# A change to a kernel

A Trainium2 kernel in raw Bass. Each change is traced through the code before it is run; then its result is given, and at the end why.

## The inputs

From the reference program:

~~~python
kernel_name = 'mk_vit_tower_cls_d1_tok_img768_r4_4b7ce9'
~~~

The reference program's inputs, by name, type and shape:

~~~text
x: float32 [64, 3, 224, 224]
cls_tok: float32 [1, 1, 192]
L0_tok_W_lin: float32 [192, 768]
L0_tok_b_lin: float32 [192]
L0_tok_cls_token: float32 [1, 192]
L0_attn_w_qkv: float32 [576, 192]
L0_attn_w_proj: float32 [192, 192]
L0_attn_b_proj: float32 [192]
L0_ffn_w_in: float32 [1024, 192]
L0_ffn_g_in: float32 [192]
L0_ffn_w_out: float32 [192, 512]
L0_ffn_g_out: float32 [512]
~~~

## The kernel

This version passes the check below. Parts that the changes do not touch are left out, as marked.

~~~python
from contextlib import ExitStack
import numpy as np
import concourse.bass as bass
from concourse import mybir
ALU = mybir.AluOpType
ACT = mybir.ActivationFunctionType
F32 = mybir.dt.float32
F32R = mybir.dt.float32r
BF16 = mybir.dt.bfloat16
AX = mybir.AxisListType
IMGS = 64
GRID = 14
PATCHES = GRID * GRID
TOKENS = PATCHES + 2
TT = TOKENS // 2
TILE = 128
TILES = IMGS * TOKENS // TILE
KDIM = 768
KC = KDIM // 128
D = 192
DC = D // 2
HEADS = 12
DH = D // HEADS
GROUPS = 3
PAIRS = HEADS // 2
QK = 2 * D
FF = 512
FC = FF // 128
LN_EPS = 1e-5
NORM_EPS = 1e-6
EPS_Q = 1e-5
MAGIC = 12582912.0
BANK = 512
XSLOT = 3
XPLACES = XSLOT * TOKENS
BBUF = 3
TBUF = 4
HRING = 16
XRING = 5 * TOKENS
QRING = 4 * TOKENS
ORING = 8 * TILE
def first_image(i):
    return TILE * i // TOKENS
def final_image(i):
    return (TILE * i + TILE - 1) // TOKENS
def final_tile(b):
    return (TOKENS * b + TOKENS - 1) // TILE
def half_steps():
    top, turn, soft, out = [], [], [], []
    for b in range(IMGS):
        for g in range(GROUPS):
            top.append(max(top[-1] + 1 if top else 0, 2 * (final_tile(b) + 2) + 2))
        turn.append(top[-1])
        for g in range(GROUPS):
            soft.append(max(soft[-1] + 1 if soft else 0, turn[-1] + 1))
        out.append(soft[-1] + 2)
    return top, turn, soft, out
MAX_AT, NMAX_AT, EXP_AT, OUT_AT = half_steps()
VALUE_AT = [EXP_AT[GROUPS * b] - 1 for b in range(IMGS)]
def projection_steps():
    steps = []
    for i in range(TILES):
        steps.append(max(steps[-1] + 1 if steps else 0, (OUT_AT[final_image(i)] + 1) // 2))
    return steps
PROJ_AT = projection_steps()
STEPS = PROJ_AT[-1] + 7
def tile_at(s):
    return [s] if 0 <= s < TILES else []
def at(when, s):
    return [when.index(s)] if s in when else []
def token_runs(i):
    runs, p = [], 0
    while p < TILE:
        half, at = divmod((TILE * i + p) % TOKENS, TT)
        n = min(TILE - p, TT - at)
        runs.append((p, half, at, n))
        p += n
    return runs
def beyond(i):
    return max(0, TILE * i % XPLACES + TILE - XPLACES)
def pieces(at, size, ring):
    at %= ring
    n = min(size, ring - at)
    return [(at, 0, n)] + ([(0, n, size - n)] if n < size else [])
def copies(stretches, size, ring):
    return np.cumsum([len(pieces(size * n, size, ring)) for n in range(stretches)]).tolist()
X_COPIES = copies(TILES, TILE, XRING)
Q_COPIES = copies(TILES, TILE, QRING)
O_COPIES = copies(IMGS, TOKENS, ORING)
MARGINS = np.cumsum([beyond(i) > 2 for i in range(TILES)]).tolist()
def runs_loaded(i, ring):
    return sum(len(token_runs(n)) for n in range(i % ring, i + 1, ring))
def build(nc, ins, out):
    (x_d, wlin_d, bias_d, wqkv_d, wproj_d, bproj_d, win_d, wout_d, gin_d, gout_d,
     cos_d, sin_d, ident_d, onehot_d) = ins
    out_rows = out.rearrange("a n d -> (a n) d")
    with ExitStack() as ctx:
        def sb(name, shape, dt=F32):
            return ctx.enter_context(nc.sbuf_tensor(name, shape, dt))
        def pb(name, shape, dt=F32):
            return ctx.enter_context(nc.psum_tensor(name, shape, dt))
        def sem(name):
            return ctx.enter_context(nc.semaphore(name))
        wlin = sb("wlin", [128, KC, D])
        wqkv = sb("wqkv", [DC, 2, 3 * D])
        wproj = sb("wproj", [DC + 1, 2, D])
        win = sb("win", [DC, 2, 2 * FF])
        wout = sb("wout", [128, FC, D])
        winq = sb("winq", [DC, 2, 2 * FF], BF16)
        woutq = sb("woutq", [128, FC, D], BF16)
        gin = sb("gin", [128, D])
        gout = sb("gout", [128, FF])
        ident = sb("ident", [128, 128])
        onehotf = sb("onehotf", [128, GROUPS, TT])
        onehot = sb("onehot", [128, GROUPS, TT], F32R)
        ones = sb("ones", [128, 128])
        mhalf = sb("mhalf", [128, 1])
        wabs = sb("wabs", [128, 2])
        wmean = sb("wmean", [128, 2])
        wscale = sb("wscale", [128, 2])
        wstep = sb("wstep", [128, 2])
# ... lines 122 to 127 left out
        qk = sb("qk", [128, 2, QK])
        ropec = sb("ropec", [128, QK])
        ropes = sb("ropes", [128, QK])
        qkp = sb("qkp", [128, 2, 2 * HEADS, 2 * DH])
        qkT = sb("qkT", [128, 2 * GROUPS, QRING])
        qkTr = sb("qkTr", [128, 2 * GROUPS, QRING], F32R)
        nmax = sb("nmax", [TT, 2, 2, 128])
        nmaxT = sb("nmaxT", [128, TOKENS], F32R)
        vaug = sb("vaug", [TT, 2, 2, HEADS, 32])
        prob = sb("prob", [TT, 2, HEADS, TOKENS])
        osb = sb("osb", [128, 2, GROUPS, TOKENS])
        rden = sb("rden", [TT, 2, HEADS])
        on = sb("on", [TT, 2, D])
        onT = sb("onT", [DC + 1, 2, ORING])
        st1 = sb("st1", [128, TBUF, 6])
        mv1 = sb("mv1", [128, TBUF, 2])
# ... lines 144 to 176 left out
        score = pb("score", [128, 4, BANK])
        turn = pb("turn", [128, 4, BANK])
        loaded_embed = sem("loaded_embed")
        loaded_attn = sem("loaded_attn")
        loaded_ffn = sem("loaded_ffn")
        setup_pool = sem("setup_pool")
        setup_dve = sem("setup_dve")
# ... lines 184 to 203 left out
        qkT_copied = sem("qkT_copied")
        qkT_rounded = sem("qkT_rounded")
        maxin_ready = sem("maxin_ready")
        max_done = sem("max_done")
        nmaxT_ready = sem("nmaxT_ready")
        nmaxT_copied = sem("nmaxT_copied")
        st_ready = sem("st_ready")
        exp_done = sem("exp_done")
        v_ready = sem("v_ready")
        v_copied = sem("v_copied")
        pv_ready = sem("pv_ready")
        o_copied = sem("o_copied")
        oT_ready = sem("oT_ready")
# ... lines 217 to 238 left out
        qy = sem("qy")
        yr_ready = sem("yr_ready")
        yiT_ready = sem("yiT_ready")
        yiT_copied = sem("yiT_copied")
        ffout_ready = sem("ffout_ready")
        out_ready = sem("out_ready")
        SETUP_POOL = 6
        ATTN_LOADS = 16 * 8
        FFN_LOADS = 16 * 6
        SUM_STEP = 5
        bank_of = {}
        block = ctx.enter_context(nc.Block())
        @block.sync
        def _(sp):
            def load(b):
                if b >= XSLOT:
                    sp.wait_ge(embedded, final_tile(b - XSLOT) + 1)
                at = TOKENS * (b % XSLOT)
                sp.dma_start(xp[:, :, at + TOKENS - PATCHES:at + TOKENS], x_d[b, :, :, :])\
                    .then_inc(x_loaded[b % XSLOT], 16)
            def load_margin(i):
                if MARGINS[i] > 1:
                    sp.wait_ge(embedded, MARGINS.index(MARGINS[i] - 1) + 1)
                n = beyond(i) - (TOKENS - PATCHES)
                at = XPLACES + TOKENS - PATCHES
                sp.dma_start(xp[:, :, at:at + n], x_d[final_image(i), :, :, 0:n]).then_inc(margin_loaded, 16)
            def load_bias(i):
                if i >= BBUF:
                    sp.wait_ge(h_ready, i - BBUF + 1)
                for p, half, at, n in token_runs(i):
                    sp.dma_start(bias[p:p + n, i % BBUF, :], bias_d[at:at + n, half, :])\
                        .then_inc(bias_loaded[i % BBUF], 16)
            def load_rope(i):
                if i >= TBUF:
                    sp.wait_ge(rope_done, i - TBUF + 1)
                for p, half, at, n in token_runs(i):
                    for k, table in ((0, cos_d), (1, sin_d)):
                        sp.dma_start(rope[p:p + n, i % TBUF, k, :], table[at:at + n, half, D:D + DH])\
                            .then_inc(rope_loaded[i % TBUF], 16)
            def store(i):
                sp.wait_ge(out_ready, i + 1)
                if i >= TBUF:
                    sp.wait_ge(stored[i % TBUF], 16 * (i // TBUF))
                sp.dma_start(out_rows[TILE * i:TILE * (i + 1), :], h[:, i % HRING, :]).then_inc(stored[i % TBUF], 16)
            load(0)
            sp.dma_start(wlin[...], wlin_d).then_inc(loaded_embed, 16)
            load_bias(0)
            load(1)
            load_bias(1)
            for t, d in ((ident, ident_d), (wqkv, wqkv_d), (wproj[0:DC, :, :], wproj_d),
                         (wproj[DC:DC + 1, 1, :], bproj_d[0:1, :])):
                sp.dma_start(t[...], d).then_inc(loaded_attn, 16)
            for r in range(4):
                sp.dma_start(onehotf[32 * r:32 * r + GROUPS, :, :], onehot_d[0:GROUPS, 0:GROUPS, :])\
                    .then_inc(loaded_attn, 16)
            load_rope(0)
            load_rope(1)
            load(2)
            for t, d in ((win, win_d), (wout, wout_d)):
                sp.dma_start(t[...], d).then_inc(loaded_ffn, 16)
            for t, d in ((gin, gin_d), (gout, gout_d)):
                sp.dma_start(t[0:TT, :], d).then_inc(loaded_ffn, 16)
                sp.dma_start(t[TT:128, :], d[0:128 - TT, :]).then_inc(loaded_ffn, 16)
            for s in range(STEPS):
                for i in tile_at(s + 1):
                    if beyond(i) > TOKENS - PATCHES:
                        load_margin(i)
                    if i > 1:
                        load_bias(i)
                for b in range(IMGS - XSLOT):
                    if final_tile(b) == s - 1:
                        load(b + XSLOT)
                for i in tile_at(s):
                    if i > 1:
                        load_rope(i)
                for i in at(PROJ_AT, s - 6):
                    store(i)
            for p in range(TBUF):
                sp.wait_ge(stored[p], 16 * len(range(p, TILES, TBUF)))
        @block.tensor
        def _(pe):
            last_turn = [0] * 4
            freed_by = [None] * 4
            def take(use, size, freed, count):
                k = min(range(5 - size), key=lambda n: (max(last_turn[n:n + size]), sum(last_turn[n:n + size])))
                for n in range(k, k + size):
                    if freed_by[n] is not None:
                        pe.wait_ge(*freed_by[n])
                    freed_by[n] = (freed, count)
                    last_turn[n] = len(bank_of) + 1
                bank_of[use] = k
                return k
            def take_score(freed, count):
                if score_freed[0] is not None:
                    pe.wait_ge(*score_freed[0])
                score_freed[0] = (freed, count)
            score_freed = [None]
            def weight_sums():
                pe.wait_ge(setup_dve, 7)
                k = take("win", 1, weights_ready, 1)
                pe.matmul(turn[:, k, 0:1], ones[0:DC, :], wabs[0:DC, 0:1], start=True, stop=True).then_inc(wsum_ready, 1)
                k = take("wout", 1, weights_ready, 2)
                pe.matmul(turn[:, k, 0:1], ones[:, :], wabs[:, 1:2], start=True, stop=True).then_inc(wsum_ready, 1)
            def embed(i):
                if i == 0:
                    pe.wait_ge(loaded_embed, 16)
                    pe.wait_ge(x_zeroed, XSLOT + 1)
                for b in range(first_image(i), final_image(i) + 1):
# ... lines 347 to 351 left out
                for c in range(KC):
                    last = pe.matmul(turn[:, k, 0:D], xp[:, c, place:place + TILE], wlin[:, c, :],
                                     start=(c == 0), stop=(c == KC - 1))
                last.then_inc(embedded, 1)
            def transpose_xn(i):
                if i == 0:
                    pe.wait_ge(loaded_attn, ATTN_LOADS)
                pe.wait_ge(xn_ready, i + 1)
                k = take(("xnT", i), 1, xT_copied, X_COPIES[i])
                for c in range(2):
                    last = pe.transpose(turn[0:DC, k, c * TILE:(c + 1) * TILE], xn[:, i % 2, c * DC:(c + 1) * DC],
                                        ident[:, :])
                last.then_inc(xnT_ready, 1)
            def project_qk(i):
                pe.wait_ge(xT_copied, X_COPIES[i])
                k = take(("qk", i), 1, qk_copied, i + 1)
                place = TILE * i % XRING
                for c in range(2):
                    last = pe.matmul(turn[:, k, 0:QK], xT[:, c, place:place + TILE], wqkv[:, c, 0:QK],
                                     start=(c == 0), stop=(c == 1))
                last.then_inc(qk_ready, 1)
            def transpose_qk(i):
                pe.wait_ge(rope_done, i + 1)
                k = take(("qkT", i), 2, qkT_copied, Q_COPIES[i])
                for side in range(2):
                    for g in range(GROUPS):
                        head = side * HEADS + 4 * g
                        last = pe.transpose(turn[:, k + side, g * TILE:(g + 1) * TILE],
                                            qkp[:, i % 2, head:head + 4, :].rearrange("p h d -> p (h d)"),
                                            ident[:, :])
                last.then_inc(qkT_ready, 1)
            def max_scores(n):
                b, g = divmod(n, GROUPS)
                pe.wait_ge(qkT_rounded, Q_COPIES[final_tile(b)])
                take_score(max_done, n + 1)
                place = TOKENS * b % QRING
                for t in range(2):
                    for r in range(4):
                        rows = slice(32 * r, 32 * r + DH)
                        last = pe.matmul(score[0:TT, r, t * TOKENS:(t + 1) * TOKENS],
                                         qkTr[rows, g, place + t * TT:place + (t + 1) * TT],
                                         qkTr[rows, GROUPS + g, place:place + TOKENS], start=True, stop=True)
                last.then_inc(maxin_ready, 1)
            def transpose_max(b):
                pe.wait_ge(max_done, 3 * b + 3)
                k = take(("nmaxT", b), 1, nmaxT_copied, b + 1)
                for t in range(2):
                    last = pe.transpose(turn[:, k, t * TT:(t + 1) * TT], nmax[:, b % 2, t, :], ident[0:TT, 0:TT])
                last.then_inc(nmaxT_ready, 1)
            def exp_scores(n):
                b, g = divmod(n, GROUPS)
                if n == 0:
                    pe.wait_ge(setup_dve, 5)
                pe.wait_ge(nmaxT_copied, b + 1)
                pe.wait_ge(qkT_copied, Q_COPIES[final_tile(b)])
                take_score(exp_done, n + 1)
                place = TOKENS * b % QRING
                for t in range(2):
                    for r in range(4):
                        pe.matmul(score[0:TT, r, t * TOKENS:(t + 1) * TOKENS], onehot[32 * r:32 * r + GROUPS, g, :],
                                  nmaxT[32 * r:32 * r + GROUPS, :], start=True, stop=False)
                    for r in range(4):
                        rows = slice(32 * r, 32 * r + DH)
                        last = pe.matmul(score[0:TT, r, t * TOKENS:(t + 1) * TOKENS],
                                         qkT[rows, GROUPS + g, place + t * TT:place + (t + 1) * TT],
                                         qkT[rows, g, place:place + TOKENS], start=False, stop=True)
                last.then_inc(st_ready, 1)
            def project_v(b):
                pe.wait_ge(xT_copied, X_COPIES[final_tile(b)])
                k = take(("v", b), 1, v_copied, b + 1)
                place = TOKENS * b % XRING
                for t in range(2):
                    for c in range(2):
                        last = pe.matmul(turn[0:TT, k, t * D:(t + 1) * D], xT[:, c, place + t * TT:place + (t + 1) * TT],
                                         wqkv[:, c, QK:3 * D], start=(c == 0), stop=(c == 1))
                last.then_inc(v_ready, 1)
            def weigh_values(n):
                b, g = divmod(n, GROUPS)
                pe.wait_ge(exp_done, n + 1)
                pe.wait_ge(v_copied, b + 1)
                k = take(("pv", n), 1, o_copied, n + 1)
                for t in range(2):
                    for r in range(4):
                        hd = 4 * g + r
                        last = pe.matmul(turn[32 * r:32 * r + 32, k, 0:TOKENS], vaug[:, b % 2, t, hd, :],
                                         prob[:, t, hd, :], start=(t == 0), stop=(t == 1), skip_group_check=True)
                last.then_inc(pv_ready, 1)
            def transpose_o(b):
                pe.wait_ge(o_copied, 3 * b + 3)
                k = take(("oT", b), 2, on_ready, b + 1)
                for t in range(2):
                    for g in range(GROUPS):
                        last = pe.transpose(turn[0:TT, k + t, g * 128:(g + 1) * 128], osb[:, b % 2, g, t * TT:(t + 1) * TT],
                                            ident[:, :])
                last.then_inc(oT_ready, 1)
            def transpose_on(b):
                pe.wait_ge(on_ready, b + 1)
                k = take(("onT", b), 1, onT_copied, O_COPIES[b])
                for c in range(2):
                    for t in range(2):
                        lo = c * TOKENS + t * TT
                        last = pe.transpose(turn[0:DC, k, lo:lo + TT], on[:, t, c * DC:(c + 1) * DC], ident[0:TT, 0:TT])
                last.then_inc(onT_ready, 1)
            def project_out(i):
                pe.wait_ge(onT_copied, O_COPIES[final_image(i)])
                k = take(("proj", i), 1, h2_ready, i + 1)
                place = TILE * i % ORING
                pe.matmul(turn[:, k, 0:D], onT[0:DC, 0, place:place + TILE], wproj[0:DC, 0, :], start=True, stop=False)
                pe.matmul(turn[:, k, 0:D], onT[:, 1, place:place + TILE], wproj[:, 1, :], start=False, stop=True)\
                    .then_inc(proj_ready, 1)
            def transpose_xr(i):
                pe.wait_ge(xr_ready, i + 1)
                k = take(("xiT", i), 1, xiT_copied, i + 1)
                for c in range(2):
                    last = pe.transpose(turn[0:DC, k, c * TILE:(c + 1) * TILE], xr[:, i % 2, c * DC:(c + 1) * DC],
                                        ident[:, :])
                last.then_inc(xiT_ready, 1)
            def ffn_in(i):
                if i == 0:
                    pe.wait_ge(weights_ready, 3)
                pe.wait_ge(xiT_copied, i + 1)
                k = take(("ffin", i), 2, y_ready, i + 1)
                for half in range(2):
                    for c in range(2):
                        last = pe.matmul(turn[:, k + half, :], xiT[:, i % TBUF, c, :],
                                         winq[:, c, half * FF:(half + 1) * FF], start=(c == 0), stop=(c == 1))
                last.then_inc(ffin_ready, 1)
            def transpose_yr(i):
                pe.wait_ge(yr_ready, i + 1)
                k = take(("yiT", i), 1, yiT_copied, i + 1)
                for c in range(FC):
                    last = pe.transpose(turn[:, k, c * TILE:(c + 1) * TILE], yr[:, i % 2, c * 128:(c + 1) * 128],
                                        ident[:, :])
                last.then_inc(yiT_ready, 1)
            def ffn_out(i):
                if i == 0:
                    pe.wait_ge(weights_ready, 4)
                pe.wait_ge(yiT_copied, i + 1)
                k = take(("ffout", i), 1, out_ready, i + 1)
                for c in range(FC):
                    last = pe.matmul(turn[:, k, 0:D], yiT[:, i % 2, c, :], woutq[:, c, :],
                                     start=(c == 0), stop=(c == FC - 1))
                last.then_inc(ffout_ready, 1)
            pe.wait_ge(setup_pool, SETUP_POOL)
            pe.wait_ge(setup_dve, 1)
            for s in range(STEPS):
                if s == SUM_STEP + 1:
# ... lines 499 to 546 left out
        def _(act):
            def copy_xT(i):
                act.wait_ge(xnT_ready, i + 1)
                over = (TILE * (i + 1) - 1 - XRING) // TOKENS
                if over >= 0:
                    act.wait_ge(v_ready, over + 1)
                src = turn[0:DC, bank_of["xnT", i], 0:2 * TILE].rearrange("p (c n) -> p c n", c=2)
                place = TILE * i % XRING
                act.activation(xT[:, :, place:place + TILE], src, ACT.Copy).then_inc(xT_copied, 1)
                for place, lo, n in pieces(TILE * i, TILE, XRING)[1:]:
                    act.activation(xT[:, :, place:place + n], src[:, :, lo:lo + n], ACT.Copy).then_inc(xT_copied, 1)
            def copy_qk(i):
                act.wait_ge(qk_ready, i + 1)
                if i >= 2:
                    act.wait_ge(rope_parts, 2 * (i - 1))
                act.activation(qk[:, i % 2, :], turn[:, bank_of["qk", i], 0:QK], ACT.Copy).then_inc(qk_copied, 1)
            def copy_qkT(i):
                act.wait_ge(qkT_ready, i + 1)
                over = (TILE * (i + 1) - 1 - QRING) // TOKENS
                if over >= 0:
                    act.wait_ge(st_ready, 3 * over + 3)
                k = bank_of["qkT", i]
                src = turn[:, k:k + 2, 0:GROUPS * TILE].rearrange("p a (g n) -> p a g n", g=GROUPS)
                for place, lo, n in pieces(TILE * i, TILE, QRING):
                    act.activation(qkT[:, :, place:place + n].rearrange("p (a g) n -> p a g n", a=2),
                                   src[:, :, :, lo:lo + n], ACT.Copy).then_inc(qkT_copied, 1)
            def copy_maxT(b):
                act.wait_ge(nmaxT_ready, b + 1)
                act.activation(nmaxT[:, :], turn[:, bank_of["nmaxT", b], 0:TOKENS], ACT.Copy).then_inc(nmaxT_copied, 1)
            def exps(n):
                b, g = divmod(n, GROUPS)
                act.wait_ge(st_ready, n + 1)
                if b >= 1:
                    act.wait_ge(pv_ready, n - GROUPS + 1)
                act.activation(prob[:, :, 4 * g:4 * g + 4, :].rearrange("p t r n -> p r t n"),
                               score[0:TT, :, 0:2 * TOKENS].rearrange("p r (t n) -> p r t n", t=2), ACT.Exp,
                               scale=DH ** -0.5).then_inc(exp_done, 1)
            def copy_v(b):
                act.wait_ge(v_ready, b + 1)
                if b >= 2:
                    act.wait_ge(pv_ready, 3 * (b - 1))
                act.activation(vaug[:, b % 2, :, :, 0:DH],
                               turn[0:TT, bank_of["v", b], 0:2 * D].rearrange("p (t h d) -> p t h d", t=2, d=DH),
                               ACT.Copy).then_inc(v_copied, 1)
            def copy_o(n):
                b, g = divmod(n, GROUPS)
                act.wait_ge(pv_ready, n + 1)
                if b >= 2:
                    act.wait_ge(oT_ready, b - 1)
                act.activation(osb[:, b % 2, g, :], turn[:, bank_of["pv", n], 0:TOKENS], ACT.Copy).then_inc(o_copied, 1)
            def copy_onT(b):
                act.wait_ge(onT_ready, b + 1)
                over = (TOKENS * (b + 1) - 1 - ORING) // TILE
                if over >= 0:
                    act.wait_ge(proj_ready, over + 1)
                src = turn[0:DC, bank_of["onT", b], 0:2 * TOKENS].rearrange("p (c n) -> p c n", c=2)
                for place, lo, n in pieces(TOKENS * b, TOKENS, ORING):
                    act.activation(onT[0:DC, :, place:place + n], src[:, :, lo:lo + n], ACT.Copy)\
                        .then_inc(onT_copied, 1)
            def copy_xiT(i):
                act.wait_ge(xiT_ready, i + 1)
                if i >= TBUF:
                    act.wait_ge(ffin_ready, i - TBUF + 1)
                act.activation(xiT[:, i % TBUF, :, :], turn[0:DC, bank_of["xiT", i], 0:2 * TILE].rearrange("p (c n) -> p c n", c=2),
                               ACT.Copy, bias=-MAGIC).then_inc(xiT_copied, 1)
            def tanh_gate(i):
                act.wait_ge(ffin_ready, i + 1)
                act.wait_ge(qx, 4 * i + 4)
                if i >= 2:
                    act.wait_ge(ag_ready, i - 1)
                act.activation(th[:, i % 2, :], turn[:, bank_of["ffin", i] + 1, :], ACT.Tanh, scale=fxh[:, i % TBUF:i % TBUF + 1])\
                    .then_inc(tanh_ready, 1)
            def sum_squares(i):
                act.wait_ge(y_ready, i + 1)
                if i >= 1:
                    act.wait_ge(ss_ready, i)
                act.activation(junk[:, :], y[:, i % 2, :], ACT.Square, accum_out=ss[:, i % TBUF:i % TBUF + 1])\
                    .then_inc(ss_ready, 1)
            def round_x(i):
                act.wait_ge(qx, 4 * i + 4)
                if i >= 2:
                    act.wait_ge(xiT_ready, i - 1)
                act.activation(xr[:, i % 2, :], u[:, i % TBUF, :], ACT.Copy, scale=sx[:, i % TBUF:i % TBUF + 1],
                               bias=MAGIC).then_inc(xr_ready, 1)
            def round_y(i):
                act.wait_ge(qy, 4 * i + 4)
                if i >= 2:
                    act.wait_ge(yiT_ready, i - 1)
                act.activation(yr[:, i % 2, :], yg[:, i % 2, :], ACT.Copy, scale=sy[:, i % TBUF:i % TBUF + 1],
                               bias=MAGIC).then_inc(yr_ready, 1)
            def copy_yiT(i):
                act.wait_ge(yiT_ready, i + 1)
                if i >= 2:
                    act.wait_ge(ffout_ready, i - 1)
                act.activation(yiT[:, i % 2, :, :], turn[:, bank_of["yiT", i], :].rearrange("p (c n) -> p c n", c=FC), ACT.Copy,
                               bias=-MAGIC).then_inc(yiT_copied, 1)
            act.wait_ge(setup_pool, SETUP_POOL)
            for s in range(STEPS):
                for i in at(PROJ_AT, s - 5):
                    round_y(i)
                for i in tile_at(s - 1):
                    copy_xT(i)
                for b in at(OUT_AT, 2 * s - 1):
# ... lines 650 to 678 left out
                for b in at(OUT_AT, 2 * s):
                    copy_onT(b)
                for i in at(PROJ_AT, s - 2):
                    sum_squares(i)
        @block.vector
        def _(dve):
            def copy_onehot():
                dve.wait_ge(loaded_attn, ATTN_LOADS)
                for r in range(4):
                    rows = slice(32 * r, 32 * r + GROUPS)
                    dve.tensor_copy(onehot[rows, :, :], onehotf[rows, :, :]).then_inc(setup_dve, 1)
            def sum_weights():
                dve.wait_ge(loaded_ffn, FFN_LOADS)
                dve.tensor_reduce(wabs[0:DC, 0:1], win[:, :, :], AX.XY, ALU.add, apply_absolute_value=True)\
                    .then_inc(setup_dve, 1)
                dve.tensor_reduce(wabs[:, 1:2], wout[:, :, :], AX.XY, ALU.add, apply_absolute_value=True)\
                    .then_inc(setup_dve, 1)
            def scale_weights():
                dve.wait_ge(wsum_ready, 2)
                dve.tensor_scalar(wmean[:, 0:1], turn[:, bank_of["win"], 0:1], 1.0 / (2 * FF * D), EPS_Q, ALU.mult,
                                  ALU.max).then_inc(weights_ready, 1)
                dve.tensor_scalar(wmean[:, 1:2], turn[:, bank_of["wout"], 0:1], 1.0 / (FF * D), EPS_Q, ALU.mult,
                                  ALU.max).then_inc(weights_ready, 1)
                dve.wait_ge(weights_ready, 2)
                dve.reciprocal(wscale[:, :], wmean[:, :]).then_inc(setup_dve, 1)
                dve.tensor_scalar(wstep[:, 0:1], wmean[:, 0:1], 0.5, None, ALU.mult).then_inc(setup_dve, 1)
                dve.tensor_scalar(wstep[:, 1:2], wmean[:, 1:2], 1.0, None, ALU.mult).then_inc(setup_dve, 1)
                dve.wait_ge(setup_dve, 10)
                dve.tensor_scalar(win[:, :, :], win[:, :, :], wscale[0:DC, 0:1], MAGIC, ALU.mult, ALU.add)\
                    .then_inc(setup_dve, 1)
            def round_win():
                dve.wait_ge(setup_dve, 11)
                dve.tensor_scalar(win[:, :, :], win[:, :, :], MAGIC + 1.0, MAGIC - 1.0, ALU.min, ALU.max)\
                    .then_inc(setup_dve, 1)
                dve.wait_ge(setup_dve, 12)
                dve.tensor_scalar(winq[:, :, :], win[:, :, :], MAGIC, None, ALU.subtract).then_inc(weights_ready, 1)
            def round_wout():
                dve.tensor_scalar(wout[:, :, :], wout[:, :, :], wscale[:, 1:2], MAGIC, ALU.mult, ALU.add)\
                    .then_inc(setup_dve, 1)
                dve.wait_ge(setup_dve, 13)
                dve.tensor_scalar(wout[:, :, :], wout[:, :, :], MAGIC + 1.0, MAGIC - 1.0, ALU.min, ALU.max)\
                    .then_inc(setup_dve, 1)
                dve.wait_ge(setup_dve, 14)
                dve.tensor_scalar(woutq[:, :, :], wout[:, :, :], MAGIC, None, ALU.subtract).then_inc(weights_ready, 1)
            def add_bias(i):
                dve.wait_ge(embedded, i + 1)
                dve.wait_ge(bias_loaded[i % BBUF], 16 * runs_loaded(i, BBUF))
                if i >= HRING:
                    dve.wait_ge(stored[i % TBUF], 16 * ((i - HRING) // TBUF + 1))
                dve.tensor_tensor(h[:, i % HRING, :], turn[:, bank_of["embed", i], 0:D], bias[:, i % BBUF, :], ALU.add).then_inc(h_ready, 1)
            def stats(i, entered, st, mv, done):
                dve.wait_ge(entered, i + 1)
                dve.bn_stats(st[:, i % TBUF, :], h[:, i % HRING, :]).then_inc(done, 1)
                dve.wait_ge(done, 2 * i + 1)
                dve.bn_aggr(mv[:, i % TBUF, :], st[:, i % TBUF, :]).then_inc(done, 1)
            def row_max(n):
                b, g = divmod(n, GROUPS)
                dve.wait_ge(maxin_ready, n + 1)
                if b >= 2:
                    dve.wait_ge(nmaxT_ready, b - 1)
                dve.tensor_reduce(nmax[:, b % 2, :, :].rearrange("p t (r j) -> p r t j", r=4)[:, :, :, g],
                                  score[0:TT, :, 0:2 * TOKENS].rearrange("p r (t n) -> p r t n", t=2),
                                  AX.X, ALU.max, negate=True).then_inc(max_done, 1)
            def normalise(b):
                dve.wait_ge(oT_ready, b + 1)
                k = bank_of["oT", b]
                o = turn[0:TT, k:k + 2, 0:GROUPS * 128].rearrange("p t (h d) -> p t h d", d=32)
                dve.reciprocal(rden[:, :, :], o[:, :, :, DH]).then_inc(rden_ready, 1)
                dve.wait_ge(rden_ready, b + 1)
                if b >= 1:
                    dve.wait_ge(onT_ready, b)
                dve.tensor_tensor(on[:, :, :].rearrange("p t (h d) -> p t h d", d=DH), o[:, :, :, 0:DH],
                                  rden[:, :, :].unsqueeze(3).broadcast_to([TT, 2, HEADS, DH]),
                                  ALU.mult).then_inc(on_ready, 1)
            def residual(i):
                dve.wait_ge(proj_ready, i + 1)
                dve.tensor_tensor(h[:, i % HRING, :], turn[:, bank_of["proj", i], 0:D], h[:, i % HRING, :], ALU.add).then_inc(h2_ready, 1)
            def gain_x(i):
                dve.wait_ge(stats2, 2 * i + 2)
                if i >= TBUF:
                    dve.wait_ge(xr_ready, i - TBUF + 1)
                dve.scalar_tensor_tensor(out=u[:, i % TBUF, :], in0=h[:, i % HRING, :],
                                         scalar=mv2[:, i % TBUF, 0:1], in1=gin[:, :], op0=ALU.subtract,
                                         op1=ALU.mult).then_inc(u_ready, 1)
                dve.wait_ge(u_ready, i + 1)
                dve.tensor_reduce(amax[:, i % TBUF:i % TBUF + 1], u[:, i % TBUF, :], AX.X, ALU.max,
                                  apply_absolute_value=True).then_inc(amax_ready, 1)
            def quant_scalars(i, chain, top, norm, a, r, scale, step, unit):
                c = slice(i % TBUF, i % TBUF + 1)
                dve.tensor_scalar(a[:, c], top[:, c], norm[:, c], EPS_Q, ALU.mult, ALU.max).then_inc(chain, 1)
                dve.wait_ge(chain, 4 * i + 1)
                dve.reciprocal(r[:, c], a[:, c]).then_inc(chain, 1)
                dve.tensor_scalar(step[:, c], a[:, c], unit, 1.0 / 127.0, ALU.mult, ALU.mult).then_inc(chain, 1)
                dve.wait_ge(chain, 4 * i + 2)
                dve.tensor_scalar(scale[:, c], norm[:, c], r[:, c], 127.0, ALU.mult, ALU.mult).then_inc(chain, 1)
            def quant_x(i):
                dve.wait_ge(amax_ready, i + 1)
                dve.wait_ge(norm2, 2 * i + 2)
                if i >= TBUF:
                    dve.wait_ge(norm3, 5 * (i - TBUF) + 1)
                quant_scalars(i, qx, amax, rstd2, ax, rx, sx, fxh, wstep[:, 0:1])
            def gated(i):
                dve.wait_ge(tanh_ready, i + 1)
                dve.scalar_tensor_tensor(out=ag[:, i % 2, :], in0=th[:, i % 2, :], scalar=1.0, in1=turn[:, bank_of["ffin", i] + 1, :],
                                         op0=ALU.add, op1=ALU.mult).then_inc(ag_ready, 1)
                dve.wait_ge(ag_ready, i + 1)
                if i >= 2:
                    dve.wait_ge(ss_ready, i - 1)
                    dve.wait_ge(yg_ready, i - 1)
                dve.tensor_tensor(y[:, i % 2, :], ag[:, i % 2, :], turn[:, bank_of["ffin", i], :], ALU.mult).then_inc(y_ready, 1)
            def max_y(i):
                dve.wait_ge(yg_ready, i + 1)
                dve.tensor_reduce(amaxy[:, i % TBUF:i % TBUF + 1], yg[:, i % 2, :], AX.X, ALU.max,
                                  apply_absolute_value=True).then_inc(amaxy_ready, 1)
            def quant_y(i):
                dve.wait_ge(amaxy_ready, i + 1)
                dve.wait_ge(norm3, 5 * i + 5)
                quant_scalars(i, qy, amaxy, kap3, ay, ry, sy, fy, wstep[:, 1:2])
            def finish(i):
                dve.wait_ge(ffout_ready, i + 1)
                dve.wait_ge(qy, 4 * i + 4)
                dve.scalar_tensor_tensor(out=h[:, i % HRING, :], in0=turn[:, bank_of["ffout", i], 0:D],
                                         scalar=fy[:, i % TBUF:i % TBUF + 1], in1=h[:, i % HRING, :],
                                         op0=ALU.mult, op1=ALU.add).then_inc(out_ready, 1)
            for k in range(XSLOT + 1):
                dve.memset(xp[:, :, TOKENS * k:TOKENS * k + TOKENS - PATCHES], 0.0).then_inc(x_zeroed, 1)
            dve.memset(ones[:, :], 1.0).then_inc(setup_dve, 1)
            for s in range(STEPS):
                if s == 2:
                    copy_onehot()
                if s == SUM_STEP:
                    sum_weights()
                if s == SUM_STEP + 1:
                    scale_weights()
                if s == SUM_STEP + 2:
                    round_win()
# ... lines 815 to 841 left out
                for b in at(OUT_AT, 2 * s + 1):
                    normalise(b)
        @block.gpsimd
        def _(pool):
            pool.memset(vaug[:, :, :, :, DH + 1:32], 0.0).then_inc(setup_pool, 1)
            pool.memset(vaug[:, :, :, :, DH:DH + 1], 1.0).then_inc(setup_pool, 1)
            pool.memset(nmax[:, :, :, :], 0.0).then_inc(setup_pool, 1)
            pool.memset(qkp[:, :, :, DH:2 * DH], 0.0).then_inc(setup_pool, 1)
            pool.memset(mhalf[:, :], -0.5).then_inc(setup_pool, 1)
            pool.wait_ge(setup_pool, SETUP_POOL - 1)
            pool.memset(onT[DC:DC + 1, :, :], 1.0).then_inc(setup_pool, 1)
            pool.wait_ge(setup_pool, SETUP_POOL)
            def norm_x(i):
                c = slice(i % TBUF, i % TBUF + 1)
# ... lines 856 to 865 left out
            def rotate(i):
# ... lines 867 to 881 left out
                pool.tensor_tensor(qkp[:, i % 2, :, 0:DH], ropec[:, :].rearrange("p (h d) -> p h d", d=DH),
                                   ropes[:, :].rearrange("p (h d) -> p h d", d=DH), ALU.add).then_inc(rope_done, 1)
            def round_qkT(i):
                pool.wait_ge(qkT_copied, Q_COPIES[i])
                over = (TILE * (i + 1) - 1 - QRING) // TOKENS
                if over >= 0:
                    pool.wait_ge(maxin_ready, 3 * over + 3)
                for place, _, n in pieces(TILE * i, TILE, QRING):
                    pool.tensor_copy(qkTr[:, :, place:place + n], qkT[:, :, place:place + n]).then_inc(qkT_rounded, 1)
            def norm_factor(i):
                c = slice(i % TBUF, i % TBUF + 1)
                pool.wait_ge(stats2, 2 * i + 2)
                pool.tensor_scalar(ve2[:, c], mv2[:, i % TBUF, 1:2], 1.0 + NORM_EPS, LN_EPS * NORM_EPS,
                                   ALU.mult, ALU.add).then_inc(norm2, 1)
                pool.wait_ge(norm2, 2 * i + 1)
                pool.tensor_tensor(rstd2[:, c], ve2[:, c], mhalf[:, :], ALU.pow).then_inc(norm2, 1)
            def gain_y(i):
                pool.wait_ge(y_ready, i + 1)
                if i >= 2:
                    pool.wait_ge(yr_ready, i - 1)
                pool.tensor_tensor(yg[:, i % 2, :], y[:, i % 2, :], gout[:, :], ALU.mult).then_inc(yg_ready, 1)
            def norm_y(i):
                c = slice(i % TBUF, i % TBUF + 1)
# ... lines 905 to 928 left out
def rope_tables():
    inv = (np.float32(1.0) / np.float32(10000.0) ** (np.arange(0, DH, 2, dtype=np.float32) / np.float32(DH)))
    freq = np.arange(TOKENS, dtype=np.float32)[:, None] * inv.astype(np.float32)[None, :]
    freq = np.repeat(freq, 2, axis=-1)
    cos, sin = np.cos(freq), np.sin(freq)
    sin = sin * np.tile(np.array([-1.0, 1.0], np.float32), DH // 2)
    scale = np.float32(DH ** -0.5)
    both = [np.concatenate([np.tile(a * scale, (1, HEADS)), np.tile(a, (1, HEADS))], axis=1) for a in (cos, sin)]
    return [np.ascontiguousarray(a.reshape(2, TT, QK).transpose(1, 0, 2), np.float32) for a in both]
def kernel(x, cls_tok, L0_tok_W_lin, L0_tok_b_lin, L0_tok_cls_token, L0_attn_w_qkv, L0_attn_w_proj,
# ... lines 939 to 945 left out
    added = np.concatenate([np.asarray(cls_tok).reshape(1, D), np.asarray(L0_tok_cls_token).reshape(1, D),
                            np.broadcast_to(np.asarray(L0_tok_b_lin), (PATCHES, D))], axis=0)
    def chunks(w, rows):
        wt = np.asarray(w).T
        return wt.reshape(wt.shape[0] // rows, rows, wt.shape[1]).transpose(1, 0, 2)
    def row(v):
        return np.broadcast_to(np.asarray(v), (TT, v.shape[-1]))
    cos, sin = rope_tables()
    onehot = np.zeros((128, PAIRS, TT), np.float32)
# ... lines 955 to 974 left out
    ins = [nc.dram_tensor(k, v.shape, F32, kind="ExternalInput").ap() for k, v in arrays.items()]
    out = nc.dram_tensor("out", (IMGS, TOKENS, D), F32, kind="ExternalOutput").ap()
# ... lines 977 to 980 left out
~~~

## The check

Each version is built for the chip and then run in the instruction-level simulator with its race detector on. The run must end, and the outputs must be finite and agree with the reference within bounds. A version can fail by a data race, a semaphore race, a deadlock, NaN or inf, wrong values, a read of memory that it has not written, or a refusal by the build. The simulator fills memory that was never written with NaN and refuses most reads of bytes that still belong to an earlier tile.

## Change 1, to the kernel above

~~~diff
--- before.py
+++ after.py
@@ -33,7 +33,7 @@
 BANK = 512
 XSLOT = 3
 XPLACES = XSLOT * TOKENS
-BBUF = 3
+BBUF = 4
 TBUF = 4
 HRING = 16
 XRING = 5 * TOKENS
@@ -52,7 +52,7 @@
             top.append(max(top[-1] + 1 if top else 0, 2 * (final_tile(b) + 2) + 2))
         turn.append(top[-1])
         for g in range(GROUPS):
-            soft.append(max(soft[-1] + 1 if soft else 0, turn[-1] + 1))
+            soft.append(max(soft[-1] + 1 if soft else 0, turn[-1] + 2))
         out.append(soft[-1] + 2)
     return top, turn, soft, out
 MAX_AT, NMAX_AT, EXP_AT, OUT_AT = half_steps()
@@ -111,8 +111,6 @@
         gin = sb("gin", [128, D])
         gout = sb("gout", [128, FF])
         ident = sb("ident", [128, 128])
-        onehotf = sb("onehotf", [128, GROUPS, TT])
-        onehot = sb("onehot", [128, GROUPS, TT], F32R)
         ones = sb("ones", [128, 128])
         mhalf = sb("mhalf", [128, 1])
         wabs = sb("wabs", [128, 2])
@@ -132,7 +130,7 @@
         qkT = sb("qkT", [128, 2 * GROUPS, QRING])
         qkTr = sb("qkTr", [128, 2 * GROUPS, QRING], F32R)
         nmax = sb("nmax", [TT, 2, 2, 128])
-        nmaxT = sb("nmaxT", [128, TOKENS], F32R)
+        nmaxT = sb("nmaxT", [128, 2, TOKENS])
         vaug = sb("vaug", [TT, 2, 2, HEADS, 32])
         prob = sb("prob", [TT, 2, HEADS, TOKENS])
         osb = sb("osb", [128, 2, GROUPS, TOKENS])
@@ -207,6 +205,7 @@
         max_done = sem("max_done")
         nmaxT_ready = sem("nmaxT_ready")
         nmaxT_copied = sem("nmaxT_copied")
+        nmax_placed = sem("nmax_placed")
         st_ready = sem("st_ready")
         exp_done = sem("exp_done")
         v_ready = sem("v_ready")
@@ -242,8 +241,8 @@
         yiT_copied = sem("yiT_copied")
         ffout_ready = sem("ffout_ready")
         out_ready = sem("out_ready")
-        SETUP_POOL = 6
-        ATTN_LOADS = 16 * 8
+        SETUP_POOL = 8
+        ATTN_LOADS = 16 * 4
         FFN_LOADS = 16 * 6
         SUM_STEP = 5
         bank_of = {}
@@ -275,44 +274,43 @@
                     for k, table in ((0, cos_d), (1, sin_d)):
                         sp.dma_start(rope[p:p + n, i % TBUF, k, :], table[at:at + n, half, D:D + DH])\
                             .then_inc(rope_loaded[i % TBUF], 16)
+            def place_max(b):
+                sp.wait_ge(nmaxT_copied, b + 1)
+                place = TOKENS * b % QRING
+                to = qkT[:, 0:GROUPS, place:place + TOKENS].rearrange("(r p) g n -> r p g n", p=32)[:, DH, :, :]
+                rows = nmaxT[:, b % 2, :].rearrange("(r p) n -> r p n", p=32)[:, 0:GROUPS, :]
+                sp.dma_start(to, rows).then_inc(nmax_placed, 16)
             def store(i):
                 sp.wait_ge(out_ready, i + 1)
                 if i >= TBUF:
                     sp.wait_ge(stored[i % TBUF], 16 * (i // TBUF))
                 sp.dma_start(out_rows[TILE * i:TILE * (i + 1), :], h[:, i % HRING, :]).then_inc(stored[i % TBUF], 16)
             load(0)
-            sp.dma_start(wlin[...], wlin_d).then_inc(loaded_embed, 16)
             load_bias(0)
             load(1)
-            load_bias(1)
-            for t, d in ((ident, ident_d), (wqkv, wqkv_d), (wproj[0:DC, :, :], wproj_d),
-                         (wproj[DC:DC + 1, 1, :], bproj_d[0:1, :])):
-                sp.dma_start(t[...], d).then_inc(loaded_attn, 16)
-            for r in range(4):
-                sp.dma_start(onehotf[32 * r:32 * r + GROUPS, :, :], onehot_d[0:GROUPS, 0:GROUPS, :])\
-                    .then_inc(loaded_attn, 16)
-            load_rope(0)
-            load_rope(1)
+            for i in range(1, BBUF):
+                load_bias(i)
+            for i in range(TBUF):
+                load_rope(i)
             load(2)
-            for t, d in ((win, win_d), (wout, wout_d)):
-                sp.dma_start(t[...], d).then_inc(loaded_ffn, 16)
-            for t, d in ((gin, gin_d), (gout, gout_d)):
-                sp.dma_start(t[0:TT, :], d).then_inc(loaded_ffn, 16)
-                sp.dma_start(t[TT:128, :], d[0:128 - TT, :]).then_inc(loaded_ffn, 16)
             for s in range(STEPS):
                 for i in tile_at(s + 1):
                     if beyond(i) > TOKENS - PATCHES:
                         load_margin(i)
-                    if i > 1:
+                    if i >= BBUF:
                         load_bias(i)
                 for b in range(IMGS - XSLOT):
                     if final_tile(b) == s - 1:
                         load(b + XSLOT)
                 for i in tile_at(s):
-                    if i > 1:
+                    if i >= TBUF:
                         load_rope(i)
                 for i in at(PROJ_AT, s - 6):
                     store(i)
+                for b in at(NMAX_AT, 2 * s):
+                    place_max(b)
+                for b in at(NMAX_AT, 2 * s + 1):
+                    place_max(b)
             for p in range(TBUF):
                 sp.wait_ge(stored[p], 16 * len(range(p, TILES, TBUF)))
         @block.tensor
@@ -334,7 +332,7 @@
                 score_freed[0] = (freed, count)
             score_freed = [None]
             def weight_sums():
-                pe.wait_ge(setup_dve, 7)
+                pe.wait_ge(setup_dve, 3)
                 k = take("win", 1, weights_ready, 1)
                 pe.matmul(turn[:, k, 0:1], ones[0:DC, :], wabs[0:DC, 0:1], start=True, stop=True).then_inc(wsum_ready, 1)
                 k = take("wout", 1, weights_ready, 2)
@@ -400,21 +398,16 @@
                 last.then_inc(nmaxT_ready, 1)
             def exp_scores(n):
                 b, g = divmod(n, GROUPS)
-                if n == 0:
-                    pe.wait_ge(setup_dve, 5)
-                pe.wait_ge(nmaxT_copied, b + 1)
+                pe.wait_ge(nmax_placed, 16 * (b + 1))
                 pe.wait_ge(qkT_copied, Q_COPIES[final_tile(b)])
                 take_score(exp_done, n + 1)
                 place = TOKENS * b % QRING
                 for t in range(2):
                     for r in range(4):
-                        pe.matmul(score[0:TT, r, t * TOKENS:(t + 1) * TOKENS], onehot[32 * r:32 * r + GROUPS, g, :],
-                                  nmaxT[32 * r:32 * r + GROUPS, :], start=True, stop=False)
-                    for r in range(4):
-                        rows = slice(32 * r, 32 * r + DH)
+                        rows = slice(32 * r, 32 * r + DH + 1)
                         last = pe.matmul(score[0:TT, r, t * TOKENS:(t + 1) * TOKENS],
                                          qkT[rows, GROUPS + g, place + t * TT:place + (t + 1) * TT],
-                                         qkT[rows, g, place:place + TOKENS], start=False, stop=True)
+                                         qkT[rows, g, place:place + TOKENS], start=True, stop=True)
                 last.then_inc(st_ready, 1)
             def project_v(b):
                 pe.wait_ge(xT_copied, X_COPIES[final_tile(b)])
@@ -572,7 +565,9 @@
                                    src[:, :, :, lo:lo + n], ACT.Copy).then_inc(qkT_copied, 1)
             def copy_maxT(b):
                 act.wait_ge(nmaxT_ready, b + 1)
-                act.activation(nmaxT[:, :], turn[:, bank_of["nmaxT", b], 0:TOKENS], ACT.Copy).then_inc(nmaxT_copied, 1)
+                if b >= 2:
+                    act.wait_ge(nmax_placed, 16 * (b - 1))
+                act.activation(nmaxT[:, b % 2, :], turn[:, bank_of["nmaxT", b], 0:TOKENS], ACT.Copy).then_inc(nmaxT_copied, 1)
             def exps(n):
                 b, g = divmod(n, GROUPS)
                 act.wait_ge(st_ready, n + 1)
@@ -640,6 +635,15 @@
                     act.wait_ge(ffout_ready, i - 1)
                 act.activation(yiT[:, i % 2, :, :], turn[:, bank_of["yiT", i], :].rearrange("p (c n) -> p c n", c=FC), ACT.Copy,
                                bias=-MAGIC).then_inc(yiT_copied, 1)
+            act.dma_start(wlin[...], wlin_d).then_inc(loaded_embed, 16)
+            for t, d in ((ident, ident_d), (wqkv, wqkv_d), (wproj[0:DC, :, :], wproj_d),
+                         (wproj[DC:DC + 1, 1, :], bproj_d[0:1, :])):
+                act.dma_start(t[...], d).then_inc(loaded_attn, 16)
+            for t, d in ((win, win_d), (wout, wout_d)):
+                act.dma_start(t[...], d).then_inc(loaded_ffn, 16)
+            for t, d in ((gin, gin_d), (gout, gout_d)):
+                act.dma_start(t[0:TT, :], d).then_inc(loaded_ffn, 16)
+                act.dma_start(t[TT:128, :], d[0:128 - TT, :]).then_inc(loaded_ffn, 16)
             act.wait_ge(setup_pool, SETUP_POOL)
             for s in range(STEPS):
                 for i in at(PROJ_AT, s - 5):
@@ -682,11 +686,6 @@
                     sum_squares(i)
         @block.vector
         def _(dve):
-            def copy_onehot():
-                dve.wait_ge(loaded_attn, ATTN_LOADS)
-                for r in range(4):
-                    rows = slice(32 * r, 32 * r + GROUPS)
-                    dve.tensor_copy(onehot[rows, :, :], onehotf[rows, :, :]).then_inc(setup_dve, 1)
             def sum_weights():
                 dve.wait_ge(loaded_ffn, FFN_LOADS)
                 dve.tensor_reduce(wabs[0:DC, 0:1], win[:, :, :], AX.XY, ALU.add, apply_absolute_value=True)\
@@ -703,22 +702,22 @@
                 dve.reciprocal(wscale[:, :], wmean[:, :]).then_inc(setup_dve, 1)
                 dve.tensor_scalar(wstep[:, 0:1], wmean[:, 0:1], 0.5, None, ALU.mult).then_inc(setup_dve, 1)
                 dve.tensor_scalar(wstep[:, 1:2], wmean[:, 1:2], 1.0, None, ALU.mult).then_inc(setup_dve, 1)
-                dve.wait_ge(setup_dve, 10)
+                dve.wait_ge(setup_dve, 6)
                 dve.tensor_scalar(win[:, :, :], win[:, :, :], wscale[0:DC, 0:1], MAGIC, ALU.mult, ALU.add)\
                     .then_inc(setup_dve, 1)
             def round_win():
-                dve.wait_ge(setup_dve, 11)
+                dve.wait_ge(setup_dve, 7)
                 dve.tensor_scalar(win[:, :, :], win[:, :, :], MAGIC + 1.0, MAGIC - 1.0, ALU.min, ALU.max)\
                     .then_inc(setup_dve, 1)
-                dve.wait_ge(setup_dve, 12)
+                dve.wait_ge(setup_dve, 8)
                 dve.tensor_scalar(winq[:, :, :], win[:, :, :], MAGIC, None, ALU.subtract).then_inc(weights_ready, 1)
             def round_wout():
                 dve.tensor_scalar(wout[:, :, :], wout[:, :, :], wscale[:, 1:2], MAGIC, ALU.mult, ALU.add)\
                     .then_inc(setup_dve, 1)
-                dve.wait_ge(setup_dve, 13)
+                dve.wait_ge(setup_dve, 9)
                 dve.tensor_scalar(wout[:, :, :], wout[:, :, :], MAGIC + 1.0, MAGIC - 1.0, ALU.min, ALU.max)\
                     .then_inc(setup_dve, 1)
-                dve.wait_ge(setup_dve, 14)
+                dve.wait_ge(setup_dve, 10)
                 dve.tensor_scalar(woutq[:, :, :], wout[:, :, :], MAGIC, None, ALU.subtract).then_inc(weights_ready, 1)
             def add_bias(i):
                 dve.wait_ge(embedded, i + 1)
@@ -804,8 +803,6 @@
                 dve.memset(xp[:, :, TOKENS * k:TOKENS * k + TOKENS - PATCHES], 0.0).then_inc(x_zeroed, 1)
             dve.memset(ones[:, :], 1.0).then_inc(setup_dve, 1)
             for s in range(STEPS):
-                if s == 2:
-                    copy_onehot()
                 if s == SUM_STEP:
                     sum_weights()
                 if s == SUM_STEP + 1:
@@ -846,7 +843,9 @@
             pool.memset(vaug[:, :, :, :, DH + 1:32], 0.0).then_inc(setup_pool, 1)
             pool.memset(vaug[:, :, :, :, DH:DH + 1], 1.0).then_inc(setup_pool, 1)
             pool.memset(nmax[:, :, :, :], 0.0).then_inc(setup_pool, 1)
-            pool.memset(qkp[:, :, :, DH:2 * DH], 0.0).then_inc(setup_pool, 1)
+            pool.memset(qkp[:, :, 0:HEADS, DH:2 * DH], 0.0).then_inc(setup_pool, 1)
+            pool.memset(qkp[:, :, HEADS:2 * HEADS, DH + 1:2 * DH], 0.0).then_inc(setup_pool, 1)
+            pool.memset(qkp[:, :, HEADS:2 * HEADS, DH:DH + 1], 1.0).then_inc(setup_pool, 1)
             pool.memset(mhalf[:, :], -0.5).then_inc(setup_pool, 1)
             pool.wait_ge(setup_pool, SETUP_POOL - 1)
             pool.memset(onT[DC:DC + 1, :, :], 1.0).then_inc(setup_pool, 1)
~~~

### Trace

1. The hunks, in order.
- `BBUF` goes from 3 to 4, touching `bias`, `bias_loaded` and `load_bias`.
- `soft` starts at `turn[-1] + 2`, which shifts `EXP_AT`, `OUT_AT` and `VALUE_AT`.
- `onehotf` and `onehot` go. `nmaxT` becomes `[128, 2, TOKENS]` F32, and the semaphore `nmax_placed` is new.
- `SETUP_POOL` is 8 and `ATTN_LOADS` is 16 * 4.
- SP gains `place_max`. Its weight loads move to the ACT queue, and its bias and rope prefetches deepen to `BBUF` and `TBUF`.
- `weight_sums` waits for 3. `exp_scores` waits on `nmax_placed` and uses one 17-row matmul instead of two.
- `copy_maxT` writes slot `b % 2` behind a wait for `16 * (b - 1)`.
- `copy_onehot` goes and the `setup_dve` waits drop by 4.
- The `qkp` pad memset is split in three, with ones at column DH of the k heads.

2. Setup counts. `setup_dve` gets 1 from `ones`, then two sums (3), then a reciprocal and two steps (6), scaled `win` (7), clamped `win` (8), scaled `wout` (9) and clamped `wout` (10). The waits 3, 6, 7, 8, 9, 10 match. Pool issues two `vaug` memsets, one `nmax`, three `qkp` and one `mhalf`: 7, equal to `SETUP_POOL - 1`. The `onT` row makes 8.

3. Load counts. ACT issues `ident`, `wqkv`, `wproj` and the bias row on `loaded_attn`: 4 * 16 = 64. `loaded_ffn` gets 2 + 4 = 6 transfers. `wlin` gives 16. Each wait takes the full total of its group, so completion order inside a group is irrelevant. These DMAs have no preceding wait on ACT and need none, because their destinations are fresh.

4. Waits lost with `copy_onehot`: DVE's wait on `loaded_attn`, and PE's `setup_dve` 5. The printed DVE code reads none of `ident`, `wqkv` or `wproj`. `transpose_xn(0)` still waits for `ATTN_LOADS` on PE before the later PE readers of these.

5. The algebra of `exp_scores`. Head 4g+r sits at partitions 32r..32r+15 of `qkT`. Row 32r+16 holds 1 on the k side, from the memset of `DH:DH + 1`, carried by `transpose_qk` and `copy_qkT`. On the q side it should hold the negative maximum. The product over 17 rows is k·q + nmax, as the one-hot matmul gave before. `row_max` puts group g of r at column 32r+g, so after the transpose it is partition 32r+g of `nmaxT`. The destination index (r, g, n) and the source index (r, p=g, n) agree, both of shape [4, 3, 198]. `start=True, stop=True` now stands on the only matmul, so nothing relies on an earlier group. Each r has its own bank, and the start partitions 0/32/64/96 are legal.

6. Does anything overwrite the `qkp` ones? The printed end of `rotate` writes `0:DH` only; its middle is left out. The three memsets are disjoint and cover columns 16..31 of all 24 heads in both slots, and Pool waits for the total afterwards.

7. Ordering of the DMA's destination. `copy_qkT` writes q row 16 as zero, so `place_max(b)` must follow it. `nmaxT_copied` b+1 follows `nmaxT_ready`, `max_done` 3b+3, `maxin_ready` and `qkT_rounded >= Q_COPIES[final_tile(b)]`. The Pool read and the ACT write of those columns are therefore both done. Tile `final_tile(b)+1` lies wholly beyond image b. On ring reuse `copy_qkT` waits for `st_ready` 3*over+3, and that score pass waited for the DMA. `place` is one of 0, 198, 396, 594, so `place + 198` never passes 792.

8. Ordering of the source. `copy_maxT(2)` overwrites slot 0 and waits for 16, one placement. `copy_maxT(3)` waits for 32.

9. Can two placements be in flight on the one semaphore? The Trainium skill's DMA page warns that such a wait can pass on the later DMA's increments. Tops are 8,9,10; 12,13,14; 15,16,17; 18,19,20, so `NMAX_AT` is 10, 14, 17, 20. First exps come at 12, 16, 19, 22. `NMAX_AT[b+1]` is at least `NMAX_AT[b] + 3`, one half step after image b's first exp. If PE walks half steps in order (the driver loop is left out), `transpose_max(b+1)` follows the wait for `16 * (b + 1)`. `place_max(b+1)` needs that transpose, hence the earlier DMA has landed. The condition holds through later images, where the gap is 3 or more.

10. Does SP now block something needed? `place_max` for half steps 2s and 2s+1 stands at the end of SP step s, after that step's loads. Its reader is two half steps later, in step s+1. SP's `store` in step s+1 may wait for work behind that score pass, but the placement was issued in step s. No cycle through SP appears.

11. Does the later exp starve a ring? For `qkT`, tile 7 overwrites image 1 (990 // 128 = 7) and waits for `st_ready` 6, from the exp at half step 18. Tile 10 waits for image 3, at 24. If the copy runs in step i+2, exp and copy share steps 9 and 12. The exp needs only its image's placement (`nmax_placed`), earlier tiles and earlier `exp_done`/`max_done`, nothing from that copy. The intra-step order is left out, so a small doubt stays. For `xT`, `VALUE_AT` falls about two steps before the overwrite.

12. Prefetch. `load_bias(4)` waits for `h_ready` 1 and is issued at s = 3, with tiles 0..3 preloaded. `load_rope(4)` waits for `rope_done` 1. `runs_loaded(i, BBUF)` follows the new modulus. The declarations of `bias` and `bias_loaded` are left out.

13. Space: 2376 bytes leave with the one-hots, 792 come with `nmaxT`, and 768 come with `bias` if it is sized by `BBUF`. The total shrinks.

14. The source pattern of `place_max`. `nmaxT[:, b % 2, :].rearrange("(r p) n -> r p n", p=32)[:, 0:GROUPS, :]` has dim 0 stepping 32 partitions and dim 1 stepping one partition. The destination steps partitions in dim 0 only. The Trainium skill's DMA page says a later dim that steps partitions builds and runs, but on the chip is applied inside the partition's row. Under that reading g = 1 would read 396 elements past the row start, in whatever tensor follows. The check is a simulator run. Whether it takes the flat index or the chip's reading is not stated; a flat reading yields exactly rows 32r+g. This is the principal uncertainty, with wrong values or a race as its consequence.

15. Weighing. Counts, ring hazards, slot reuse and the 17-row product close on printed lines, apart from the driver order and the middle of `rotate`, which are left out. The riskiest new access is the DMA write to row DH of `qkT`. It is closed before by `sp.wait_ge(nmaxT_copied, b + 1)` and after by `pe.wait_ge(nmax_placed, 16 * (b + 1))`. The source's partition step is a silicon hazard that the simulator may well not show. The forecast is a pass, held with moderate confidence.

Verdict before the run: it passes the check (chance of passing: 62 in 100).

### Result

The version was refused by the build.

~~~text
AssertionError: Cannot rearrange SBTensorHandle or PSumTensorHandle across different partitions
  line 976, in kernel: build(nc, ins, out)
  line 250, in build: @block.sync
  line 311, in _: place_max(b)
  line 280, in place_max: to = qkT[:, 0:GROUPS, place:place + TOKENS].rearrange("(r p) g n -> r p g n", p=32)[:, DH, :, :]
~~~

## Why change 1 failed

Another version passed the same check. Against the failing version (the hunks that bear on the fault; 2 others are left out):

~~~diff
--- before.py
+++ after.py
@@ -129,8 +129,8 @@
         qkp = sb("qkp", [128, 2, 2 * HEADS, 2 * DH])
         qkT = sb("qkT", [128, 2 * GROUPS, QRING])
         qkTr = sb("qkTr", [128, 2 * GROUPS, QRING], F32R)
-        nmax = sb("nmax", [TT, 2, 2, 128])
-        nmaxT = sb("nmaxT", [128, 2, TOKENS])
+        nmax = sb("nmax", [TT, 2, 2, HEADS])
+        nmaxT = sb("nmaxT", [HEADS, 2, TOKENS])
         vaug = sb("vaug", [TT, 2, 2, HEADS, 32])
         prob = sb("prob", [TT, 2, HEADS, TOKENS])
         osb = sb("osb", [128, 2, GROUPS, TOKENS])
@@ -277,9 +277,9 @@
             def place_max(b):
                 sp.wait_ge(nmaxT_copied, b + 1)
                 place = TOKENS * b % QRING
-                to = qkT[:, 0:GROUPS, place:place + TOKENS].rearrange("(r p) g n -> r p g n", p=32)[:, DH, :, :]
-                rows = nmaxT[:, b % 2, :].rearrange("(r p) n -> r p n", p=32)[:, 0:GROUPS, :]
-                sp.dma_start(to, rows).then_inc(nmax_placed, 16)
+                for g in range(GROUPS):
+                    sp.dma_start(qkT[DH:128:32, g, place:place + TOKENS], nmaxT[4 * g:4 * g + 4, b % 2, :])\
+                        .then_inc(nmax_placed, 16)
             def store(i):
                 sp.wait_ge(out_ready, i + 1)
                 if i >= TBUF:
@@ -394,11 +394,11 @@
                 pe.wait_ge(max_done, 3 * b + 3)
                 k = take(("nmaxT", b), 1, nmaxT_copied, b + 1)
                 for t in range(2):
-                    last = pe.transpose(turn[:, k, t * TT:(t + 1) * TT], nmax[:, b % 2, t, :], ident[0:TT, 0:TT])
+                    last = pe.transpose(turn[0:HEADS, k, t * TT:(t + 1) * TT], nmax[:, b % 2, t, :], ident[0:TT, 0:TT])
                 last.then_inc(nmaxT_ready, 1)
             def exp_scores(n):
                 b, g = divmod(n, GROUPS)
-                pe.wait_ge(nmax_placed, 16 * (b + 1))
+                pe.wait_ge(nmax_placed, 16 * GROUPS * (b + 1))
                 pe.wait_ge(qkT_copied, Q_COPIES[final_tile(b)])
                 take_score(exp_done, n + 1)
                 place = TOKENS * b % QRING
@@ -566,8 +566,8 @@
             def copy_maxT(b):
                 act.wait_ge(nmaxT_ready, b + 1)
                 if b >= 2:
-                    act.wait_ge(nmax_placed, 16 * (b - 1))
-                act.activation(nmaxT[:, b % 2, :], turn[:, bank_of["nmaxT", b], 0:TOKENS], ACT.Copy).then_inc(nmaxT_copied, 1)
+                    act.wait_ge(nmax_placed, 16 * GROUPS * (b - 1))
+                act.activation(nmaxT[:, b % 2, :], turn[0:HEADS, bank_of["nmaxT", b], 0:TOKENS], ACT.Copy).then_inc(nmaxT_copied, 1)
             def exps(n):
                 b, g = divmod(n, GROUPS)
                 act.wait_ge(st_ready, n + 1)
@@ -735,7 +735,7 @@
                 dve.wait_ge(maxin_ready, n + 1)
                 if b >= 2:
                     dve.wait_ge(nmaxT_ready, b - 1)
-                dve.tensor_reduce(nmax[:, b % 2, :, :].rearrange("p t (r j) -> p r t j", r=4)[:, :, :, g],
+                dve.tensor_reduce(nmax[:, b % 2, :, 4 * g:4 * g + 4].rearrange("p t r -> p r t"),
                                   score[0:TT, :, 0:2 * TOKENS].rearrange("p r (t n) -> p r t n", t=2),
                                   AX.X, ALU.max, negate=True).then_inc(max_done, 1)
             def normalise(b):
@@ -842,7 +842,6 @@
         def _(pool):
             pool.memset(vaug[:, :, :, :, DH + 1:32], 0.0).then_inc(setup_pool, 1)
             pool.memset(vaug[:, :, :, :, DH:DH + 1], 1.0).then_inc(setup_pool, 1)
-            pool.memset(nmax[:, :, :, :], 0.0).then_inc(setup_pool, 1)
             pool.memset(qkp[:, :, 0:HEADS, DH:2 * DH], 0.0).then_inc(setup_pool, 1)
             pool.memset(qkp[:, :, HEADS:2 * HEADS, DH + 1:2 * DH], 0.0).then_inc(setup_pool, 1)
             pool.memset(qkp[:, :, HEADS:2 * HEADS, DH:DH + 1], 1.0).then_inc(setup_pool, 1)
~~~

The message names the line in `place_max` that builds `to`: `qkT[:, 0:GROUPS, place:place + TOKENS].rearrange("(r p) g n -> r p g n", p=32)[:, DH, :, :]`. Axis 0 of this SBUF slice is the 128 partitions. The pattern splits it into r = 4 and p = 32 before `[:, DH, :, :]` can reduce it, and the builder asserts that an SBUF or PSUM handle is not rearranged across partitions. That rule comes from the message. It fires at the first `place_max` call, while the SP block is traced, so no simulator run takes place.

The next line, for `rows`, splits `nmaxT` the same way. Python never reached it, so its refusal is likely, not run.

The repair drops both rearranges. `qkT[DH:128:32, g, place:place + TOKENS]` takes partitions 16, 48, 80 and 112 by a stepped slice. `nmaxT[4 * g:4 * g + 4, b % 2, :]` takes four adjacent rows, which the layout 4g + r in `row_max` and the 12-row transpose supply. There is one DMA per group, so the waits count `16 * GROUPS`. This cures the construction and also removes the source's second partition dimension. The DMA page of the Trainium skill says a view such as `(k p) f -> p k f` builds and runs; here the message disagrees, since the builder refused a split of the partition axis.

On a chip. The build refuses this version, so no program exists and nothing reaches a chip.

The trace in hindsight. Step 14 went wrong, after step 5 had accepted the shapes alone. Step 5 matched both sides as `[4, 3, 198]`. Step 14 then judged the final patterns: "The destination steps partitions in dim 0 only". That holds for the end result, but the code reaches it through `.rearrange("(r p) g n -> r p g n", p=32)`, whose intermediate view has two partition axes. Whether the builder would form that view was never asked. The step leaned on the skill's remark that such a view builds, and worried only about the source.

The printed code gave a warning. The on-chip rearranges of the earlier kernel, such as `"p a (g n) -> p a g n"` and `"p t (r j) -> p r t j"`, leave `p` whole and in front. The only printed pattern that regroups the first axis is `out.rearrange("a n d -> (a n) d")`, on a DRAM tensor. The two new patterns were the first among the printed lines to split partitions, and the forecast gave the build no share of the doubt. The recounted semaphore totals, half steps and bytes in the other steps hold.

To carry over. When a change adds a DMA view of an SBUF tensor in raw Bass (an `SBTensorHandle`), check each intermediate `rearrange` as well as the final pattern: this builder refuses one that splits the partition axis of such a handle, even if a later index leaves a single partition step.
